# First-block attention per head group: vector-engine 32x32 transposes, row-tiled context matmuls, values staged through DRAM, and re-budgeted SBUF slots

A Trainium2 kernel in Tile, reviewed for correctness before it was run.

## The reference

~~~python
import numpy as np
import jax
import jax.numpy as jnp
def _softmax(x, axis=-1):
    return jax.nn.softmax(x, axis=axis)
def _gelu(x):
    return jax.nn.gelu(x, approximate=True)
def _silu(x):
    return jax.nn.silu(x)
def _sigmoid(x):
    return jax.nn.sigmoid(x)
def _layernorm(x, axis=-1, eps=1e-05):
    m = jnp.mean(x, axis=axis, keepdims=True)
    v = jnp.var(x, axis=axis, keepdims=True)
    return (x - m) / jnp.sqrt(v + eps)
def _scatter_add(tgt, idx, src, axis=0):
    return tgt.at[idx].add(src)
def _segment_sum(src, seg, n):
    return jax.ops.segment_sum(src, seg, n)
kernel_name = 'mk_recurrent_d1_jaxref_r8_f6554f'
def setup_inputs(seed: int=0):
    np.random.seed(seed)
    _w = jnp.asarray
    def _L0_attn_setup():
        import jax, jax.numpy as jnp
        import numpy as np
        B, L, D = (2, 256, 256)
        H, G, E = (16, 4, 128)
        KV = H // G
        OUT = D
        key = jax.random.key(seed)
        ks = jax.random.split(key, 12)
        s_in = 1.0 / np.sqrt(D)
        s_o = 1.0 / np.sqrt(H * E)
        return {'x': jax.random.normal(ks[0], (B, L, D), jnp.float32), 'Wq': jax.random.normal(ks[1], (D, H * E), jnp.float32) * s_in, 'bq': jnp.zeros((H * E,), jnp.float32), 'Wk': jax.random.normal(ks[2], (D, KV * E), jnp.float32) * s_in, 'bk': jnp.zeros((KV * E,), jnp.float32), 'Wv': jax.random.normal(ks[3], (D, KV * E), jnp.float32) * s_in, 'bv': jnp.zeros((KV * E,), jnp.float32), 'Wo': jax.random.normal(ks[4], (H * E, OUT), jnp.float32) * s_o, 'bo': jnp.zeros((OUT,), jnp.float32), 'gamma': jnp.ones((OUT,), jnp.float32), 'beta': jnp.zeros((OUT,), jnp.float32)}
    _L0_attn_in = _L0_attn_setup()
    def _L0_ffn_setup():
        import jax, jax.numpy as jnp
        import numpy as np
        HIDDEN = 256
        INTER = 1024
        BATCH, LOCAL_SEQ = (2, 512)
        key = jax.random.key(seed)
        k1, k2, k3 = jax.random.split(key, 3)
        h_shard = jax.random.normal(k1, (BATCH, LOCAL_SEQ, HIDDEN), dtype=jnp.float32)
        w_gate_up = jax.random.normal(k2, (2 * INTER, HIDDEN), dtype=jnp.float32) * 0.02
        w_down = jax.random.normal(k3, (HIDDEN, INTER), dtype=jnp.float32) * 0.02
        return {'h_shard': h_shard, 'w_gate_up': w_gate_up, 'w_down': w_down}
    _L0_ffn_in = _L0_ffn_setup()
    _d = {'L0_attn_x': _L0_attn_in['x'], 'L0_attn_Wq': _L0_attn_in['Wq'], 'L0_attn_bq': _L0_attn_in['bq'], 'L0_attn_Wk': _L0_attn_in['Wk'], 'L0_attn_bk': _L0_attn_in['bk'], 'L0_attn_Wv': _L0_attn_in['Wv'], 'L0_attn_bv': _L0_attn_in['bv'], 'L0_attn_Wo': _L0_attn_in['Wo'], 'L0_attn_bo': _L0_attn_in['bo'], 'L0_attn_gamma': _L0_attn_in['gamma'], 'L0_attn_beta': _L0_attn_in['beta'], 'L0_ffn_w_gate_up': _L0_ffn_in['w_gate_up'], 'L0_ffn_w_down': _L0_ffn_in['w_down']}
    _x0 = _d['L0_attn_x']
    _d['L0_attn_x'] = jax.random.normal(jax.random.fold_in(jax.random.key(seed), 1), (4, 512, 256), dtype=_x0.dtype)
    del _x0
    return _d
def reference(L0_attn_x, L0_attn_Wq, L0_attn_bq, L0_attn_Wk, L0_attn_bk, L0_attn_Wv, L0_attn_bv, L0_attn_Wo, L0_attn_bo, L0_attn_gamma, L0_attn_beta, L0_ffn_w_gate_up, L0_ffn_w_down):
    def _L0_attn_ref(x, Wq, bq, Wk, bk, Wv, bv, Wo, bo, gamma, beta):
        import jax, jax.numpy as jnp
        import numpy as np
        B, L, D = (2, 256, 256)
        H, G, E = (16, 4, 128)
        KV = H // G
        OUT = D
        b, l, _ = x.shape
        Q = (x @ Wq + bq).reshape(b, l, H, E)
        K = (x @ Wk + bk).reshape(b, l, KV, E)
        V = (x @ Wv + bv).reshape(b, l, KV, E)
        K = jnp.broadcast_to(K[:, :, None, :, :], (b, l, G, KV, E)).reshape(b, l, H, E)
        V = jnp.broadcast_to(V[:, :, None, :, :], (b, l, G, KV, E)).reshape(b, l, H, E)
        scores = jnp.einsum('blhe,bmhe->bhlm', Q, K) / np.sqrt(E).astype(np.float32)
        mask = jnp.triu(jnp.ones((l, l), jnp.float32), k=1) * -1000000000.0
        attn = jax.nn.softmax(scores + mask[None, None, :, :], axis=-1)
        ctx = jnp.einsum('bhlm,bmhe->blhe', attn, V).reshape(b, l, H * E)
        y = jax.nn.gelu(ctx @ Wo + bo, approximate=False)
        r = x + y
        mu = jnp.mean(r, axis=-1, keepdims=True)
        var = jnp.var(r, axis=-1, keepdims=True)
        return (r - mu) * jax.lax.rsqrt(var + 1e-05) * gamma + beta
    def _L0_ffn_ref(h_shard, w_gate_up, w_down):
        import jax, jax.numpy as jnp
        import numpy as np
        HIDDEN = 256
        INTER = 1024
        BATCH, LOCAL_SEQ = (2, 512)
        batch, local_seq, hidden = h_shard.shape
        gate_up = jnp.einsum('bsh,oh->bso', h_shard, w_gate_up)
        gate, up = jnp.split(gate_up, 2, axis=-1)
        h = jax.nn.silu(gate) * up
        out = jnp.einsum('bsi,hi->bsh', h, w_down)
        return out
    x = L0_attn_x
    xn = _layernorm(x, axis=-1)
    s = _L0_attn_ref(xn, L0_attn_Wq, L0_attn_bq, L0_attn_Wk, L0_attn_bk, L0_attn_Wv, L0_attn_bv, L0_attn_Wo, L0_attn_bo, L0_attn_gamma, L0_attn_beta)
    g = _silu(_L0_ffn_ref(xn, L0_ffn_w_gate_up, L0_ffn_w_down))
    x = x + s * g
    return x
_drawn_inputs = setup_inputs
def setup_inputs(seed=0):
    import zlib
    import numpy as np
    out = dict(_drawn_inputs(seed))
    spreads = {'L0_attn_bq': (0.0, 0.8),
     'L0_attn_bk': (0.0, 0.8),
     'L0_attn_bv': (0.0, 0.8),
     'L0_attn_bo': (0.0, 0.8),
     'L0_attn_gamma': (1.0, 0.6),
     'L0_attn_beta': (0.0, 0.8)}
    factors = {'L0_attn_Wq': 8.0,
     'L0_attn_Wk': 8.0,
     'L0_attn_Wv': 8.0,
     'L0_attn_Wo': 8.0,
     'L0_ffn_w_gate_up': 2.798}
    for name, (base, spread) in spreads.items():
        noise = np.random.default_rng([zlib.crc32(name.encode()), seed]).standard_normal(out[name].shape)
        drawn = base * np.exp(spread * noise) if base else spread * noise
        out[name] = jnp.asarray(drawn.astype(out[name].dtype))
    for name, factor in factors.items():
        out[name] = (out[name] * factor).astype(out[name].dtype)
    return out
~~~

## The kernel before

This version passed the check below.

~~~python
import math
from contextlib import ExitStack, contextmanager, nullcontext
import concourse.bass as bass
import concourse.tile as tile
from concourse import mybir
from concourse.bass import ds, ts
from concourse.masks import make_identity
from concourse._compat import with_exitstack
F32 = mybir.dt.float32
F32R = mybir.dt.float32r
AF = mybir.ActivationFunctionType
ALU = mybir.AluOpType
PSUM = bass.MemoryType.PSUM
DRAM = bass.MemoryType.DRAM
P = 128
EPS = 1e-5
S = 32
MASK = -1e9
HIGHEST = 3.4028235e38
TUNE = {'a0': 0.119, 'a1': 0.3, 's0': 0.673, 's1': 0.335, 't0': 0.293, 't1': 0.231, 'w0': 0.519, 'w1': 0.5, 'o0': -0.076, 'o1': 0.537, 'gelu_at': (0, 1), 'gelu_pos': 0.0, 'fin_g': 1, 'fin_pos': 0.616, 'gelu_behind': 'ctx', 'qd': (1, 2, 1, 0), 'l0': 0.295, 'l1': 0.095, 'l2': 0.234, 'end': {'tab': -1.229, 'T1': 0.136, 'W1': 0.362, 'T0': 0.1, 'W0': 1.019, 'Ob': 0.072, 'Obs': 0.05, 'O1': 0.6, 'O1s': 0, 'O0': 1.0199999999999998, 'key': 'ctx', 'keyb': 'pT', 'G3': 0.1, 'F3': 0.101, 'Gb': 0.5, 'Fb': 0.65, 'vec': True}}
@with_exitstack
def kernel_body(
    ctx: ExitStack,
    tc: tile.TileContext,
    x: bass.AP,
    wq: bass.AP,
    bqT: bass.AP,
    wk: bass.AP,
    bkT: bass.AP,
    wv: bass.AP,
    bvT: bass.AP,
    wo: bass.AP,
    bo: bass.AP,
    gamma: bass.AP,
    beta: bass.AP,
    wguT: bass.AP,
    wdT: bass.AP,
    out: bass.AP,
):
    nc = tc.nc
    B, L, D = x.shape
    E = bqT.shape[0]
    H = bqT.shape[1]
    KV = bkT.shape[1]
    G = H // KV
    INTER = wdT.shape[0]
    NT = L // P
    ND = D // P
    NI = INTER // P
    assert E == P and L == 512 and KV * E == 512 and G == 4 and ND == 2
    SCALE = 1.0 / math.sqrt(E)
    const = ctx.enter_context(tc.tile_pool(name="const", bufs=1))
    work = ctx.enter_context(tc.tile_pool(name="work", bufs=2))
    psum = ctx.enter_context(tc.tile_pool(name="psum", bufs=2, space=PSUM))
    dram = ctx.enter_context(tc.tile_pool(name="dram", bufs=1, space=DRAM))
    latest = {}
    @contextmanager
    def behind(*keys):
        with ExitStack() as stack:
            for k in keys:
                for ins in latest[k]:
                    stack.enter_context(tc.issue_after(ins.ins))
            yield
    def pair(tag, bufs, name, n=512):
        return work.tile([P, 2, n], F32R, tag=tag, bufs=bufs, name=name)
    def split_psum(dst, src, bias=None):
        hi, lo = dst[:, 0], dst[:, 1]
        if bias is None:
            first = nc.scalar.copy(hi, src)
            second = nc.vector.tensor_tensor(lo, src, hi.bitcast(F32), ALU.subtract)
        else:
            first = nc.scalar.activation(hi, src, AF.Identity, bias=bias)
            second = nc.vector.scalar_tensor_tensor(lo, src, bias, hi.bitcast(F32), ALU.add, ALU.subtract)
        return first, second
    def product(out_ap, lhs, rhs, first, last, **kw):
        nc.tensor.matmul(out_ap, lhs[0], rhs[0], start=first, stop=False, **kw)
        nc.tensor.matmul(out_ap, lhs[0], rhs[1], start=False, stop=False, **kw)
        nc.tensor.matmul(out_ap, lhs[1], rhs[0], start=False, stop=last, **kw)
    mhalf = const.tile([P, NT], F32, name="mhalf")
    nc.gpsimd.memset(mhalf, -0.5)
    warm = const.tile([P, 1], F32, name="warm")
    nc.scalar.activation(warm, mhalf[:, 0:1], AF.Silu)
    def split_sbuf(dst, src, hi_on, lo_on):
        if hi_on is nc.scalar:
            nc.scalar.copy(dst[0], src)
        else:
            hi_on.tensor_scalar(dst[0], src, 1.0, 1.0, ALU.mult, ALU.mult)
        lo_on.tensor_tensor(dst[1], src, dst[0].bitcast(F32), ALU.subtract)
    def load_w(name, views, hi_on=None, lo_on=None):
        st = work.tile([P, 1024], F32, tag="stage", bufs=2, name=f"st_{name}")
        at = 0
        for v in views:
            n = math.prod(v.shape[1:])
            dst = st[:, ds(at, n)]
            if len(v.shape) == 3:
                dst = dst.rearrange("p (a n) -> p a n", a=v.shape[1])
            nc.sync.dma_start(dst, v)
            at += n
        w = work.tile([P, 2, 1024], F32R, tag="w", bufs=10, name=f"w_{name}")
        n = 512
        for k in range(1024 // n):
            split_sbuf(
                (w[:, 0, ts(k, n)], w[:, 1, ts(k, n)]), st[:, ts(k, n)], hi_on or nc.gpsimd, lo_on or nc.gpsimd
            )
        return w
    p_tiles = [const.tile([P, NT, L], F32, name=f"p{k}") for k in range(2)]
    def clear(p, n):
        for t in range(NT - 1):
            nc.gpsimd.memset(p[:, t, ds(n - P + (t + 1) * S, P - (t + 1) * S)], 0.0)
    def load_x(b):
        if b < 2:
            t = work.tile([P, NT, D], F32, tag="xT", bufs=2, name=f"x_{b}")
        else:
            t = p_tiles[0][:, ts(b - 2, 2)].rearrange("p a n -> p (a n)").rearrange("p (t d) -> p t d", d=D)
        if b > 0:
            nc.sync.dma_start(t, x[b].rearrange("(t p) d -> p t d", p=P))
        return t
    gu_v = wguT.rearrange("(c p) (u f) -> c p u f", p=P, u=2)
    wd_v = wdT.rearrange("(f p) n -> p f n", p=P)
    wq_v = wq.rearrange("(c p) (r g e) -> c g p r e", p=P, r=G, g=KV)
    wo_v = wo.rearrange("(r g e) n -> g e r n", r=G, g=KV)
    xs = {0: load_x(0)}
    st_first = work.tile([P, ND, 2, 2, P], F32, tag="stage", bufs=2, name="st_gu0")
    def load_first(f):
        for c in range(ND):
            nc.sync.dma_start(st_first[:, c, :, f], gu_v[c][:, :, ts(f, P)])
    for t in range(0, NT, 2):
        for k in range(2):
            nc.sync.dma_start(xs[0][:, t + k], x[0, ts(t + k, P)])
        load_first(t // 2)
    w_first = work.tile([P, 2, 1024], F32R, tag="w", bufs=10, name="w_gu0")
    def split_first(f, lo_on=None):
        v = w_first.rearrange("p s (c u f n) -> p s c u f n", c=ND, u=2, f=2)
        for c in range(ND):
            split_sbuf((v[:, 0, c, :, f], v[:, 1, c, :, f]), st_first[:, c, :, f], nc.scalar, lo_on or nc.gpsimd)
    ident = const.tile([P, P], F32, name="ident")
    make_identity(nc, ident)
    warm_up = psum.tile([P, P], F32, tag="y0", bufs=1, name="warm_up")
    for _ in range(16):
        nc.tensor.transpose(warm_up, ident, ident)
    mv = const.tile([P, B, NT, 2], F32, name="mv")
    rstd = const.tile([P, B, NT], F32, name="rstd")
    def moments(dst, src, name):
        st = work.tile([P, nc.vector.BN_STATS_DIM], F32, tag="st", bufs=4, name=name)
        nc.vector.bn_stats(st, src)
        nc.vector.bn_aggr(dst, st)
    def inverse_root(dst, var):
        nc.vector.tensor_scalar(dst, var, EPS, 1.0, ALU.add, ALU.mult)
        nc.gpsimd.tensor_tensor(dst, dst, mhalf[:, : dst.shape[1]], ALU.pow)
    def stats(b, t0, t1):
        for t in range(t0, t1):
            moments(mv[:, b, t], xs[b][:, t], f"st_{b}_{t}")
        inverse_root(rstd[:, b, t0:t1], mv[:, b, t0:t1, 1])
    xT_dram = [dram.tile([P, ND, 2, L], F32, tag=f"xT{b}", name=f"xT_dram_{b}") for b in range(B)]
    fin_dram = [dram.tile([P, NT, 3, D], F32, tag=f"fin{b}", name=f"fin_dram_{b}") for b in range(B)]
    def normed(b, t):
        xn = work.tile([P, D], F32, tag="xn", bufs=2, name=f"xn_{b}_{t}")
        nc.vector.tensor_scalar(
            xn, xs[b][:, t], mv[:, b, t, 0:1], rstd[:, b, t : t + 1], ALU.subtract, ALU.mult
        )
        nc.sync.dma_start(fin_dram[b][:, t, 0], xn)
        return xn
    xT = {}
    def transposed(b, t):
        if t == 0:
            xT[b] = [pair("pt", 4, f"xT_{b}_{c}") for c in range(ND)]
        xn = [normed(b, t), normed(b, t + 1)]
        pt = psum.tile([P, ND, 2, P], F32, tag="t", bufs=2, name=f"pxt_{b}_{t}")
        for c in range(ND):
            for k in range(2):
                nc.tensor.transpose(pt[:, c, k], xn[k][:, ts(c, P)], ident)
        for c in range(ND):
            dst = xT[b][c][:, :, ds(t * P, 2 * P)]
            latest["xT"] = split_psum(dst, pt[:, c].rearrange("p k q -> p (k q)"))
        if t + 2 == NT:
            for c in range(ND):
                nc.sync.dma_start(xT_dram[b][:, c], xT[b][c].bitcast(F32))
    def reload(b):
        xT[b] = [pair("xT", 2, f"xT_{b}_{c}_again") for c in range(ND)]
        for c in range(ND):
            nc.sync.dma_start(xT[b][c].bitcast(F32), xT_dram[b][:, c])
    def x_pair(b, c):
        return xT[b][c][:, 0], xT[b][c][:, 1]
    stats(0, 0, 1)
    stats(0, 1, 2)
    stats(0, 2, 3)
    stats(0, 3, 4)
    transposed(0, 0)
    split_first(0)
    transposed(0, 2)
    split_first(1)
    wgu = [w_first]
    mask = const.tile([P, L], F32, name="mask")
    nc.gpsimd.memset(mask, 0.0)
    for r in range(G):
        nc.gpsimd.affine_select(
            out=mask[ts(r, S), ds(L - S, S)],
            in_=mask[ts(r, S), ds(L - S, S)],
            compare_op=ALU.is_ge,
            fill=MASK / SCALE,
            base=0,
            pattern=[[-1, S]],
            channel_multiplier=1,
        )
    for s in range(1, 4):
        with behind("xT"):
            wgu.append(
                load_w(
                    f"gu{s}",
                    [gu_v[c][:, :, ts(s, 256)] for c in range(ND)],
                    nc.scalar,
                    nc.gpsimd if s == 2 else nc.vector,
                )
            )
    for b in range(1, B):
        xs[b] = load_x(b)
    wd = [load_w(f"d{s}", [wd_v[:, ts(s, 4)]]) for s in range(2)]
    bq_sb = const.tile([P, H], F32, name="bq_sb")
    bk_sb = const.tile([P, KV], F32, name="bk_sb")
    bv_sb = const.tile([P, KV], F32, name="bv_sb")
    bo_sb = const.tile([P, D], F32, name="bo_sb")
    gb_sb = work.tile([P, 2, D], F32, tag="q0", bufs=2, name="gb_sb")
    gamma_sb, beta_sb = gb_sb[:, 0], gb_sb[:, 1]
    nc.sync.dma_start(gamma_sb, gamma.partition_broadcast(P))
    nc.sync.dma_start(beta_sb, beta.partition_broadcast(P))
    nc.sync.dma_start(bk_sb, bkT)
    nc.sync.dma_start(bq_sb, bqT)
    nc.sync.dma_start(bv_sb, bvT)
    nc.sync.dma_start(bo_sb, bo.partition_broadcast(P))
    ff_tags = [("s", 2), ("s", 2), ("t", 2), ("t", 2), ("mm", 1), ("c", 1)]
    def h_tiles(b):
        if b % 2 == 0 or b + 1 == B:
            for k in range(2 if b % 2 == 0 else 1):
                t = work.tile([P, G, 2, L], F32R, tag="q", bufs=2, name=f"hq_{b}_{k}")
                yield from (t[:, r] for r in range(G))
        else:
            yield from (pair("k", 4, f"hk_{b}_{k}") for k in range(4))
        if b % 2:
            yield from (pair("v", 5, f"hv_{b}_{k}") for k in range(4))
    n_ff = 0
    places = None
    inner = {}
    def gate_up(b, f):
        nonlocal n_ff, places
        ps = []
        w = wgu[f // 2]
        for u in range(2):
            tags = ff_tags if b + 1 < B else ff_tags[:4]
            tag, bufs = tags[n_ff % len(tags)]
            n_ff += 1
            ps.append(psum.tile([P, L], F32, tag=tag, bufs=bufs, name=f"pg_{b}_{f}_{u}"))
        parts = 2 if (b, f) == (0, 0) else 1
        n = L // parts
        for m in range(parts):
            for u in range(2):
                for c in range(ND):
                    at = c * 512 + u * 256 + (f % 2) * P
                    hi, lo = x_pair(b, c)
                    product(
                        ps[u][:, ts(m, n)],
                        (w[:, 0, ds(at, P)], w[:, 1, ds(at, P)]),
                        (hi[:, ts(m, n)], lo[:, ts(m, n)]),
                        m == 0 and c == 0,
                        c == ND - 1,
                        skip_group_check=parts > 1,
                    )
        h = work.tile([P, L], F32, tag="ctx", bufs=2, name=f"h_{b}_{f}")
        nc.scalar.activation(h, ps[0], AF.Silu)
        nc.vector.tensor_tensor(h, h, ps[1], ALU.mult)
        if f == 0:
            places = h_tiles(b)
        hT = next(places)
        nc.scalar.copy(hT[:, 0], h)
        nc.vector.tensor_tensor(hT[:, 1], h, hT[:, 0].bitcast(F32), ALU.subtract)
        inner[b, f] = hT
    def down(b, t):
        pd = psum.tile([P, D], F32, tag=f"y{t % 2}", bufs=1, name=f"pd_{b}_{t}")
        for f in range(NI):
            hT = inner[b, f][:, :, ts(t, P)]
            w = wd[f // 4][:, :, ts(f % 4, D)]
            product(pd, (hT[:, 0], hT[:, 1]), (w[:, 0], w[:, 1]), f == 0, f == NI - 1)
        g = work.tile([P, 3, D], F32, tag="gate", bufs=2, name=f"gate_{b}_{t}")
        latest.setdefault("gate", []).append(nc.scalar.activation(g[:, 0], pd, AF.Silu))
        eng = nc.gpsimd if b + 1 < B else nc.vector
        eng.tensor_tensor(g[:, 1], g[:, 0], gamma_sb, ALU.mult)
        eng.tensor_tensor(g[:, 2], g[:, 0], beta_sb, ALU.mult)
        eng.tensor_tensor(g[:, 2], g[:, 2], xs[b][:, t], ALU.add)
        nc.sync.dma_start(fin_dram[b][:, t, 1:], g[:, 1:])
    kT, vv, qT, probs, pT, ctxT = {}, {}, {}, {}, {}, {}
    wqs, wos = {}, {}
    q0, k0 = {}, {}
    banks = ["mm", "c"]
    def free_bank():
        banks.append(banks.pop(0))
        return banks[-1]
    def whole(dst, t):
        nc.gpsimd.tensor_tensor(dst, t[:, 0].bitcast(F32), t[:, 1].bitcast(F32), ALU.add)
    def keys(b, g):
        pk = psum.tile([P, L], F32, tag=free_bank(), bufs=1, name=f"pk_{b}_{g}")
        for c in range(ND):
            at = c * 512 + g * E
            product(pk, (wk_sb[:, 0, ds(at, E)], wk_sb[:, 1, ds(at, E)]), x_pair(b, c), c == 0, c == ND - 1)
        k = pair("k", 4, f"kT_{b}_{g}")
        split_psum(k, pk, bk_sb[:, g : g + 1])
        kT[b, g] = k
        k0[b, g] = work.tile([P, P], F32, tag="k0", bufs=2, name=f"k0_{b}_{g}")
        whole(k0[b, g], k[:, :, :P])
    def values(b, t):
        pv = psum.tile([P, KV * E], F32, tag=free_bank(), bufs=1, name=f"pv_{b}_{t}")
        for c in range(ND):
            xp = x_pair(b, c)
            product(
                pv,
                (xp[0][:, ts(t, P)], xp[1][:, ts(t, P)]),
                (wv_sb[:, 0, ts(c, 512)], wv_sb[:, 1, ts(c, 512)]),
                c == 0,
                c == ND - 1,
            )
        v = pair("v", 5, f"v_{b}_{t}")
        split_psum(v, pv)
        vv[b, t] = v
    def queries(b, g, r):
        h = r * KV + g
        pq = psum.tile([P, L], F32, tag=free_bank(), bufs=1, name=f"pq_{b}_{h}")
        w = wqs[g]
        for c in range(ND):
            at = c * 512 + r * E
            product(pq, (w[:, 0, ds(at, E)], w[:, 1, ds(at, E)]), x_pair(b, c), c == 0, c == ND - 1)
        if r == 0:
            qT[b, g] = work.tile([P, 2, L // S, G, S], F32R, tag="q", bufs=2, name=f"qT_{b}_{g}")
            q0[b, g] = work.tile([P, NT, G, S], F32, tag="q0", bufs=2, name=f"q0_{b}_{g}")
        q = qT[b, g][:, :, :, r]
        split_psum(q, pq.rearrange("p (t n) -> p t n", n=S), bq_sb[:, h : h + 1])
        whole(q0[b, g][:, :, r], q[:, :, :NT])
    def scores(b, g, i, t):
        n = (i + 1) * P
        seen = i * P + (t + 1) * S
        k = kT[b, g]
        if t == 0:
            if (b, g, i) in steps[-3:]:
                p = work.tile([P, NT, n], F32, tag="w", bufs=10, name=f"p_{b}_{g}_{i}")
                clear(p, n)
            else:
                p = p_tiles[steps.index((b, g, i)) % 2][:, :, L - n :]
            least = work.tile([P, NT], F32, tag="least", bufs=3, name=f"least_{b}_{g}_{i}")
            total = work.tile([P, NT], F32, tag="total", bufs=3, name=f"total_{b}_{g}_{i}")
            probs[b, g, i] = p, least, total
        p, least, total = probs[b, g, i]
        r = t
        ps = psum.tile([P, L], F32, tag="s", bufs=2, name=f"ps_{b}_{g}_{i}_{t}")
        if i == 0:
            q = q0[b, g][:, t].rearrange("p r n -> p (r n)")
            nc.tensor.matmul(ps[:, :seen], q, k0[b, g][:, :seen], start=True, stop=True)
        else:
            q = qT[b, g][:, :, i * NT + t].rearrange("p s r n -> p s (r n)")
            product(
                ps[:, :seen],
                (q[:, 0], q[:, 1]),
                (k[:, 0, :seen], k[:, 1, :seen]),
                True,
                True,
            )
        pr = p[:, t, :seen]
        nc.vector.tensor_tensor_reduce(
            pr,
            ps[:, :seen],
            mask[:, L - seen :],
            scale=-SCALE,
            scalar=HIGHEST,
            op0=ALU.add,
            op1=ALU.min,
            accum_out=least[:, r : r + 1],
        )
        with behind("gate") if (b, g, i) == (0, 0, 0) else nullcontext():
            exp = nc.scalar.activation(
                pr,
                pr,
                AF.Exp,
                bias=least[:, r : r + 1],
                scale=-1.0,
                accum_out=total[:, r : r + 1],
            )
        if r == 0:
            latest["exp"] = []
        latest["exp"].append(exp)
        if (b, g) == (B - 1, KV - 1):
            latest[f"exp{i}"] = latest["exp"]
        latest["dve"] = [nc.vector.reciprocal(total[:, r : r + 1], total[:, r : r + 1])]
        latest["pool"] = [nc.gpsimd.tensor_scalar(pr, pr, total[:, r : r + 1], 1.0, ALU.mult, ALU.mult)]
    def transposed_probs(b, g, i, j):
        p = probs[b, g, i][0]
        pt = psum.tile([P, G, NT, S], F32, tag="t", bufs=2, name=f"pt_{b}_{g}_{i}_{j}")
        for t in range(NT):
            nc.tensor.transpose(pt[:, :, t], p[:, t, ts(j, P)], ident)
        t = pair("pt", 4, f"pT_{b}_{g}_{i}_{j}")
        latest["pT"] = split_psum(t, pt.rearrange("p r t n -> p (r t n)"))[:1]
        pT[b, g, i, j] = t
    def weighted(b, g, i, j):
        if j == 0:
            tag = "mm" if (b, g, i) == steps[-1] else "c"
            ctxT[b, g, i] = psum.tile([P, G * P], F32, tag=tag, bufs=1, name=f"pc_{b}_{g}_{i}")
        pc = ctxT[b, g, i]
        t = pT.pop((b, g, i, j))
        v = vv[b, j][:, :, ts(g, E)]
        product(pc, (v[:, 0], v[:, 1]), (t[:, 0], t[:, 1]), j == 0, j == i)
        if j == i:
            c = pair("stage" if (b, g, i) == steps[-1] else "ctx", 2, f"ctxT_{b}_{g}_{i}")
            latest["ctx"] = split_psum(c, pc, bv_sb[:, g : g + 1])[:1]
            ctxT[b, g, i] = c
    acc, ys = {}, {}
    mv2 = const.tile([P, B, NT, 2], F32, name="mv2")
    def projected(b, g, i, r):
        first = g == 0 and r == 0 and i < 2
        if first:
            acc[b, i] = psum.tile([P, 2, D], F32, tag=f"y{i}", bufs=1, name=f"py_{b}_{i}")
        py = acc[b, i % 2][:, i // 2]
        c = ctxT[b, g, i]
        product(
            py,
            (c[:, 0, ts(r, P)], c[:, 1, ts(r, P)]),
            (wos[g][:, 0, ts(r, D)], wos[g][:, 1, ts(r, D)]),
            first,
            g == KV - 1 and r == G - 1,
            skip_group_check=True,
        )
        if g == KV - 1 and r == G - 1:
            if b not in ys:
                ys[b] = work.tile([P, NT, D], F32, tag="stage", bufs=2, name=f"y_{b}")
            nc.vector.tensor_tensor(ys[b][:, i], py, bo_sb, ALU.add)
    def activated(b, tiles):
        t0, t1 = min(tiles), max(tiles) + 1
        nc.scalar.activation(ys[b][:, t0:t1], ys[b][:, t0:t1], AF.Gelu)
    fin = {}
    def load_fin(b, t, tag="gate"):
        fin[b, t] = work.tile([P, 3, D], F32, tag=tag, bufs=2, name=f"fin_{b}_{t}")
        nc.sync.dma_start(fin[b, t], fin_dram[b][:, t])
    def finished(b, t, last):
        y = ys[b][:, t]
        f = fin.pop((b, t))
        (nc.vector if last else nc.gpsimd).tensor_tensor(y, y, f[:, 0], ALU.add)
        moments(mv2[:, b, t], y, f"st2_{b}_{t}")
        rs = work.tile([P, 1], F32, tag="rs2", name=f"rs2_{b}_{t}")
        inverse_root(rs, mv2[:, b, t, 1:2])
        nc.vector.scalar_tensor_tensor(y, y, mv2[:, b, t, 0:1], f[:, 1], ALU.subtract, ALU.mult)
        nc.vector.scalar_tensor_tensor(y, y, rs, f[:, 2], ALU.mult, ALU.add)
        nc.sync.dma_start(out[b].rearrange("(t p) d -> t p d", p=P)[t], y)
    for b in range(1, B):
        with behind("xT"):
            stats(b, 0, NT)
    wk_sb = load_w("k", [wk.rearrange("(c p) n -> p c n", p=P)])
    wv_sb = load_w("v", [wv.rearrange("(c p) n -> p c n", p=P)])
    def load_group(g, half=None):
        if half != 1:
            wqs[g] = load_w(f"q{g}", [wq_v[c, g] for c in range(ND)])
        if half != 0:
            wos[g] = load_w(f"o{g}", [wo_v[g]])
    load_group(0)
    steps = []
    for b in range(B):
        for g in range(KV):
            order = range(NT)
            if (b, g) == (B - 1, KV - 1):
                order = reversed(order)
            steps += [(b, g, i) for i in order]
    for b in range(B):
        for f in range(NI):
            gate_up(b, f)
            if b > 0 and f < NT:
                down(b - 1, f)
            if b + 1 < B:
                if f in (3, 5):
                    transposed(b + 1, f - 3)
                if b + 2 == B and f == NI - 1:
                    reload(0)
            elif f == 1:
                keys(0, 0)
            elif f < 2:
                pass
            elif f < 6:
                queries(0, 0, f - 2)
            elif f == 6:
                values(0, 0)
            else:
                keys(0, 1)
    for t in range(NT):
        down(B - 1, t)
    for p in p_tiles:
        clear(p, L)
    for r in range(G):
        scores(0, 0, 0, r)
        if r > 1:
            keys(0, r)
    values(0, 1)
    banks = ["mm"]
    load_group(1)
    def ahead(b, g, n):
        if g == 0 and n + 1 < NT and (b, n) != (0, 0):
            yield values, (b, n + 1)
        dist = TUNE.get("qd", (1, 1, 1, 1))
        mine = range(sum(dist[:n]), sum(dist[: n + 1]))
        if g + 1 < KV:
            for r in mine:
                yield queries, (b, g + 1, r)
        elif b + 1 < B:
            if n == 0:
                reload(b + 1)
            yield keys, (b + 1, n)
            for r in mine:
                yield queries, (b + 1, 0, r)
            if n == NT - 1:
                yield values, (b + 1, 0)
    def load_group_behind(g, half):
        with behind("pool"):
            load_group(g, half)
    def finished_behind(b, t):
        with behind("pool", "dve"):
            finished(b, t, False)
    def activated_behind(b, tiles):
        with behind(TUNE.get("gelu_behind", "ctx")):
            activated(b, tiles)
    for s, (b, g, i) in enumerate(steps[:-2]):
        n = s % NT
        chunks = []
        for m, (f, a) in enumerate(ahead(b, g, n)):
            pos = TUNE.get("a0", 0.01) + TUNE.get("a1", 0.3) * m
            chunks.append((min(pos, -1.0) if f is queries and n == NT - 1 else pos, f, a))
        for r in range(G):
            if s + 4 < len(steps):
                chunks.append((TUNE.get("s0", 0.05) + TUNE.get("s1", 0.17) * r, scores, steps[s + 1] + (r,)))
            elif s + 4 == len(steps):
                for m in range(1, 4):
                    chunks.append((TUNE.get("l0", 0.05) + TUNE.get("l1", 0.17) * r + TUNE.get("l2", 0.1) * m, scores, steps[s + m] + (r,)))
        for j in range(i + 1):
            chunks.append((TUNE.get("t0", 0.2) + TUNE.get("t1", 0.4) * j / (i + 1), transposed_probs, (b, g, i, j)))
            chunks.append((TUNE.get("w0", 0.45) + TUNE.get("w1", 0.5) * j / (i + 1), weighted, (b, g, i, j)))
        if s > 0:
            for r in range(G):
                chunks.append((TUNE.get("o0", 0.1) + TUNE.get("o1", 0.12) * r, projected, steps[s - 1] + (r,)))
        if b > 0:
            if (g, n) == TUNE.get("gelu_at", (0, NT - 1)):
                chunks.append((TUNE.get("gelu_pos", 0.0), activated_behind, (b - 1, range(NT))))
                chunks.append((0.2, load_fin, (b - 1, 0)))
            elif g == TUNE.get("fin_g", 1):
                if n + 1 < NT:
                    chunks.append((0.2, load_fin, (b - 1, n + 1)))
                chunks.append((TUNE.get("fin_pos", 0.7), finished_behind, (b - 1, n)))
        if b == 0 and g + 2 < KV and n in (1, 2):
            chunks.append((0.9, load_group_behind, (g + 2, n - 1)))
        for _, f, a in sorted(chunks, key=lambda c: c[0]):
            f(*a)
    third, before, s1, s0 = steps[-4:]
    for m, st in enumerate((third, before, s1, s0)):
        load_fin(B - 1, st[2], ("gate", "xT")[m // 2])
    def table():
        with behind(*(f"exp{i}" for i in range(NT))):
            nc.scalar.activation(warm, mhalf[:, 0:1], AF.Gelu)
    def activated_last(t, key):
        with behind(key):
            activated(B - 1, [t])
    E_ = TUNE.get("end", {})
    chunks = [(E_.get("tab", -1.0), table, ())]
    for j in range(s1[2] + 1):
        chunks.append((E_.get("T1", 0.0), transposed_probs, s1 + (j,)))
        chunks.append((E_.get("W1", 0.3), weighted, s1 + (j,)))
    for j in range(s0[2] + 1):
        chunks.append((E_.get("T0", 0.1), transposed_probs, s0 + (j,)))
        chunks.append((E_.get("W0", 0.4), weighted, s0 + (j,)))
    for r in range(G):
        chunks.append((E_.get("Ob", 0.2) + E_.get("Obs", 0.05) * r, projected, before + (r,)))
        chunks.append((E_.get("O1", 0.6) + E_.get("O1s", 0.0) * r, projected, s1 + (r,)))
        chunks.append((E_.get("O0", 0.7), projected, s0 + (r,)))
    key = E_.get("key", "exp0")
    chunks.append((E_.get("G3", 0.15), activated_last, (third[2], key)))
    chunks.append((E_.get("F3", 0.16), finished, (B - 1, third[2], False)))
    chunks.append((E_.get("Gb", 0.5), activated_last, (before[2], E_.get("keyb", "exp0"))))
    chunks.append((E_.get("Fb", 0.65), finished, (B - 1, before[2], False)))
    for _, f, a in sorted(chunks, key=lambda c: c[0]):
        f(*a)
    for _, _, t in (s1, s0):
        activated(B - 1, [t])
        finished(B - 1, t, E_.get("vec", True) or t == s0[2])
def kernel(
    L0_attn_x,
    L0_attn_Wq,
    L0_attn_bq,
    L0_attn_Wk,
    L0_attn_bk,
    L0_attn_Wv,
    L0_attn_bv,
    L0_attn_Wo,
    L0_attn_bo,
    L0_attn_gamma,
    L0_attn_beta,
    L0_ffn_w_gate_up,
    L0_ffn_w_down,
):
    import numpy as _np
    import concourse.bacc as _bacc
    from concourse.bass_utils import run_bass_kernel_spmd as _run
    given = {
        "x": L0_attn_x,
        "wq": L0_attn_Wq,
        "bqT": _np.asarray(L0_attn_bq).reshape(-1, P).T,
        "wk": L0_attn_Wk,
        "bkT": _np.asarray(L0_attn_bk).reshape(-1, P).T,
        "wv": L0_attn_Wv,
        "bvT": _np.asarray(L0_attn_bv).reshape(-1, P).T,
        "wo": L0_attn_Wo,
        "bo": L0_attn_bo,
        "gamma": L0_attn_gamma,
        "beta": L0_attn_beta,
        "wguT": _np.asarray(L0_ffn_w_gate_up).T,
        "wdT": _np.asarray(L0_ffn_w_down).T,
    }
    nc = _bacc.Bacc("TRN2", target_bir_lowering=False, num_devices=1, dynamic_dma_scratch_size=1024)
    arrays, args = {}, []
    for name, a in given.items():
        a = _np.ascontiguousarray(a)
        arrays[f"in_{name}_dram"] = a
        args.append(
            nc.dram_tensor(f"in_{name}_dram", a.shape, mybir.dt.from_np(a.dtype), kind="ExternalInput").ap()
        )
    shape = arrays["in_x_dram"].shape
    args.append(nc.dram_tensor("out_0_dram", shape, F32, kind="ExternalOutput").ap())
    with tile.TileContext(nc, schedule_with_timeline_sim=True) as tc:
        kernel_body(tc, *args)
    r = _run(nc, [arrays], core_ids=[0])
    return r.results[0]["out_0_dram"]
~~~

## The change

For the diagonal block `i == 0` of each head group except the last, the change replaces the PE transposes of the probabilities with VectorE 32x32 block transposes into the unused columns 0..127 of the probability buffer. The context product then runs as four concurrent K=32 row tiles, one per head of the group, and skips the causal zeros. The values of the first 128 keys are written to DRAM once per batch and read back replicated over the four partition quadrants as `vr`. The 4 KiB per partition that `vr` needs comes from cutting the `pt` tag from four buffers to three.

~~~diff
--- before.py
+++ after.py
@@ -162,9 +162,9 @@
         return xn
     xT = {}
     def transposed(b, t):
         if t == 0:
-            xT[b] = [pair("pt", 4, f"xT_{b}_{c}") for c in range(ND)]
+            xT[b] = [pair("pt", 3, f"xT_{b}_{c}") for c in range(ND)]
         xn = [normed(b, t), normed(b, t + 1)]
         pt = psum.tile([P, ND, 2, P], F32, tag="t", bufs=2, name=f"pxt_{b}_{t}")
         for c in range(ND):
             for k in range(2):
@@ -318,8 +318,16 @@
             )
         v = pair("v", 5, f"v_{b}_{t}")
         split_psum(v, pv)
         vv[b, t] = v
+        if t == 0:
+            nc.sync.dma_start(v_dram[b].rearrange("g p s e -> p s g e"), v.bitcast(F32).rearrange("p s (g e) -> p s g e", g=KV))
+    def values_beside(b, g):
+        vr[b, g] = work.tile([P, P // S, 2, E], F32R, tag="vr", bufs=1, name=f"vr_{b}_{g}")
+        for r in range(G):
+            nc.sync.dma_start(vr[b, g][ts(r, S)].bitcast(F32), v_dram[b][g].rearrange("(c k) s e -> k c s e", k=S))
+    vr = {}
+    v_dram = [dram.tile([KV, P, 2, E], F32, tag=f"v{b}", name=f"v_dram_{b}") for b in range(B)]
     def queries(b, g, r):
         h = r * KV + g
         pq = psum.tile([P, L], F32, tag=free_bank(), bufs=1, name=f"pq_{b}_{h}")
         w = wqs[g]
@@ -388,15 +396,53 @@
         latest["dve"] = [nc.vector.reciprocal(total[:, r : r + 1], total[:, r : r + 1])]
         latest["pool"] = [nc.gpsimd.tensor_scalar(pr, pr, total[:, r : r + 1], 1.0, ALU.mult, ALU.mult)]
     def transposed_probs(b, g, i, j):
         p = probs[b, g, i][0]
+        if i == 0 and (b, g, i) not in steps[-3:]:
+            u = p_tiles[steps.index((b, g, i)) % 2][:, :, :P]
+            for t in range(NT):
+                nc.vector.transpose(
+                    u.rearrange("p c (t q) -> p c t q", q=S)[:, : t + 1, t],
+                    p[:, t, : (t + 1) * S].rearrange("p (c k) -> p c k", k=S),
+                )
+            t = pair("pt", 3, f"pT_{b}_{g}_{i}_{j}")
+            hi, lo = (t[:, k].rearrange("p (c n) -> p c n", c=NT) for k in range(2))
+            nc.scalar.copy(hi, u)
+            nc.vector.tensor_tensor(lo, u, hi.bitcast(F32), ALU.subtract)
+            pT[b, g, i, j] = t
+            return
         pt = psum.tile([P, G, NT, S], F32, tag="t", bufs=2, name=f"pt_{b}_{g}_{i}_{j}")
         for t in range(NT):
             nc.tensor.transpose(pt[:, :, t], p[:, t, ts(j, P)], ident)
-        t = pair("pt", 4, f"pT_{b}_{g}_{i}_{j}")
+        t = pair("pt", 3, f"pT_{b}_{g}_{i}_{j}")
         latest["pT"] = split_psum(t, pt.rearrange("p r t n -> p (r t n)"))[:1]
         pT[b, g, i, j] = t
     def weighted(b, g, i, j):
+        if i == 0 and (b, g, i) not in steps[-3:]:
+            tags = [("c", 1), ("t", 2), ("t", 2), ("mm", 1)]
+            pcs = [
+                psum.tile([P, P], F32, tag=tag, bufs=bufs, name=f"pc_{b}_{g}_{i}_{r}") for r, (tag, bufs) in enumerate(tags)
+            ]
+            t = pT.pop((b, g, i, j)).rearrange("p k (c n) -> p k c n", c=NT)
+            v = vr[b, g]
+            for c in range(NT):
+                at = ds(c * S, P - c * S)
+                for a, d in ((0, 0), (0, 1), (1, 0)):
+                    for r in range(G):
+                        nc.tensor.matmul(
+                            pcs[r][:, at],
+                            v[ts(r, S), c, a],
+                            t[ts(r, S), d, c, at],
+                            start=c == 0 and a == d,
+                            stop=c == NT - 1 and a == 1,
+                            skip_group_check=True,
+                            tile_position=(r * S, 0),
+                        )
+            c = pair("ctx", 2, f"ctxT_{b}_{g}_{i}")
+            for r in range(G):
+                latest["ctx"] = split_psum(c[:, :, ts(r, P)], pcs[r], bv_sb[:, g : g + 1])[:1]
+            ctxT[b, g, i] = c
+            return
         if j == 0:
             tag = "mm" if (b, g, i) == steps[-1] else "c"
             ctxT[b, g, i] = psum.tile([P, G * P], F32, tag=tag, bufs=1, name=f"pc_{b}_{g}_{i}")
         pc = ctxT[b, g, i]
@@ -517,11 +563,16 @@
             finished(b, t, False)
     def activated_behind(b, tiles):
         with behind(TUNE.get("gelu_behind", "ctx")):
             activated(b, tiles)
+    values_beside(0, 0)
     for s, (b, g, i) in enumerate(steps[:-2]):
         n = s % NT
         chunks = []
+        if n == 2 and b * KV + g + 1 < B * KV:
+            chunks.append((0.9, values_beside, divmod(b * KV + g + 1, KV)) if g + 1 < KV else (0.9, lambda: None, ()))
+        if n == 0 and g == 0 and b > 0:
+            values_beside(b, 0)
         for m, (f, a) in enumerate(ahead(b, g, n)):
             pos = TUNE.get("a0", 0.01) + TUNE.get("a1", 0.3) * m
             chunks.append((min(pos, -1.0) if f is queries and n == NT - 1 else pos, f, a))
         for r in range(G):
~~~

## The check

The check is the build for the chip, then a run in the instruction-level simulator with its race detector on. The run must end, and the outputs must be finite and agree with the reference within bounds. The ways it can end:

A. it passes
B. a data race: two accesses to the same memory (SBUF, PSUM or DRAM) that nothing orders, a PSUM bank conflict among them
C. a semaphore race: a wait that different increments can meet, or an increment or clear that is not ordered with a wait and can change what the wait sees
D. deadlock or hang: instructions wait on each other for ever, whether the build finds the cycle, the simulator stops, or the run times out
E. NaN or inf turns up in an output or on the way
F. wrong values: finite, but they differ from the reference by more than the check allows
G. a read of memory that was never written or still holds another tile's data, or an access out of bounds
H. the build refuses the kernel: no space, an operand or instruction that the hardware rules do not allow, or a check of the builder such as low-precision accumulation
I. the chip stops the program with an error

## The review, before the run

**Block transposes.** For `i == 0`, `p` is columns 384..511 of the buffer and `u` is columns 0..127, so the two are disjoint. Every affected step index is a multiple of 4, so `u` always lies in `p_tiles[0]`. The loads of `x[2]` and `x[3]` fill that tile completely. The blocks of `u` with c > t are therefore stale but finite when `nc.scalar.copy(hi, u)` reads them. The matmuls skip them through `at = ds(c * S, P - c * S)`. The zero tails left by `clear` are untouched. Safe.

**Row-tiled product.** Partition r*32+k of `vr` holds key c*32+k, which matches `u`. The four `pcs` tiles lie in four banks, so no two row tiles share a bank. `start` is set once per bank, on the full 128 columns, and later `c` passes accumulate on subsets. The three hi/lo terms are complete, and the (r, query) column order is what `projected` expects. Safe.

**`vr` and `v_dram`.** `values(b, 0)` precedes each `values_beside(b, g)` in the code, and both ends are tiles whose accesses Tile tracks. With one buffer, the next load waits for the previous group's `weighted`. The load for the last group is never read, which is harmless. The float32 bitcast load into an F32R tile follows `reload`.

**SBUF space.** `vr` is 4*2*128*4 = 4096 bytes per partition. One `pt` pair is 2*512*4 = 4096 bytes. The net change is zero.

**`pt` slots in attention.** For `i == 3`, four `transposed_probs` (0.293 to 0.466) precede the first `weighted` (0.519). With three slots the fourth split waits for `weighted` j = 0, which does not depend on it. The end section needs exactly three. This stalls without a cycle.

**`pt` slots in the feed-forward phase.** This place deserves the least trust. `transposed` takes two `pt` tiles per batch. `transposed(1, 0)` runs after `gate_up(0, 3)`, while both `xT_0_*` tiles are read until `gate_up(0, 7)`. Four are live at once, and the tag now has three.
- `xT_1_0` takes the third slot. The first write of `xT_1_1` waits for an `xT_0_*` tile to be released, which comes only after the matmuls of `gate_up(0, 7)`.
- `pxt_1_0` (PSUM tag `t`, two slots) holds both `c` halves. Its `c = 1` half cannot be evacuated, so it keeps one `t` slot.
- `gate_up(0, 4)` has `n_ff` 8 and 9, giving tags `t`, `t`. It can pass through the one remaining slot, because Silu frees `ps[0]` before `ps[1]` is first written.
- `transposed(1, 2)`, after f = 5, puts `pxt_1_2` in that slot. Its `c = 1` half also targets `xT_1_1`, so it is stuck too.
- `gate_up(0, 6)` has `n_ff` 12 and 13, giving `s`, `s`, and proceeds.
- `gate_up(0, 7)` has `n_ff` 14 and 15, giving `t`, `t`. Both slots are held.

The cycle closes. `pg_0_7_0` waits for `pxt_1_0` or `pxt_1_2`; these wait for `xT_1_1`; that waits for an `xT_0_*` release; and that waits for `gate_up(0, 7)`. Tiles of one tag are first written in code order, so `pg_0_7_0` cannot pass ahead of `pxt_1_2`. With four buffers both pairs fitted exactly.

**Builder rules.** The rules for `nc.vector.transpose` and `tile_position` would fire earlier, while instructions are created. The `v_dram` store has a four-dimensional DRAM side (p, s, g, e with strides 256, 128, 32768, 1), while the existing weight loads have three dimensions each. A dimension limit there would refuse the kernel. `nc.vector.transpose` on three-dimensional float32 views and `tile_position` at row 96 are smaller doubts. The Trainium skill's TensorE page allows row tiles starting at 0, 32, 64 and 96.

A 6%, B 2%, C 1%, D 68%, E 1%, F 4%, G 2%, H 15%, I 1%

Forecast: D

## The result

The version deadlocked.

~~~text
DeadlockException: Deadlock detected!
Tile xT_0_0_again_1150 (needed by I-1152, InstDMACopy from kernel.py::181) is waiting for a slot of tag 'xT' of pool 'work' (bufs=2); all of that tag's slots are held by x_0_72, x_1_215.
Tile xT_1_1_410 (needed by I-424, InstTensorCopy from kernel.py::69) is waiting for a slot of tag 'pt' of pool 'work' (bufs=3); all of that tag's slots are held by xT_0_0_135, xT_0_1_136, xT_1_0_409.
Tile pg_0_7_0_501 (needed by I-503, InstMatmult from kernel.py::76) is waiting for a slot of tag 't' of pool 'psum' (bufs=2); all of that tag's slots are held by pxt_1_0_417, pxt_1_2_471.
Tile xn_2_2_781 (needed by I-782, InstTensorScalarPtr from kernel.py::158) is waiting for a slot of tag 'xn' of pool 'work' (bufs=2); all of that tag's slots are held by xn_2_0_726, xn_2_1_729.
Tile pd_0_2_642 (needed by I-643, InstMatmult from kernel.py::76) is waiting for a slot of tag 'y0' of pool 'psum' (bufs=1); all of that tag's slots are held by pd_0_0_540.
Tile pg_1_3_0_673 (needed by I-675, InstMatmult from kernel.py::76) is waiting for a slot of tag 'mm' of pool 'psum' (bufs=1); all of that tag's slots are held by pg_1_0_0_520.
Tile pg_1_3_1_674 (needed by I-681, InstMatmult from kernel.py::76) is waiting for a slot of tag 'c' of pool 'psum' (bufs=1); all of that tag's slots are held by pg_1_0_1_521.
Tile pd_0_3_693 (needed by I-694, InstMatmult from kernel.py::76) is waiting for a slot of tag 'y1' of pool 'psum' (bufs=1); all of that tag's slots are held by pd_0_1_591.
Tile pg_1_4_0_741 (needed by I-743, InstMatmult from kernel.py::76) is waiting for a slot of tag 's' of pool 'psum' (bufs=2); all of that tag's slots are held by pg_1_1_0_571, pg_1_1_1_572.
Tile w_q1_1705 (needed by I-1706, InstTensorScalarPtr from kernel.py::87) is waiting for a slot of tag 'w' of pool 'work' (bufs=10); all of that tag's slots are held by w_d0_221, w_d1_228, w_gu0_82, w_gu1_194, w_gu2_202, w_gu3_210, w_k_293, w_o0_315, w_q0_308, w_v_300.
Tile st_q2_1909 (needed by I-1910, InstDMACopy from kernel.py::97) is waiting for a slot of tag 'stage' of pool 'work' (bufs=2); all of that tag's slots are held by st_o1_1710, st_q1_1702.
If the tiles on a line above must be live at the same time, raise bufs= for their tag or give some of them another tag.
  line 676, in kernel: with tile.TileContext(nc, schedule_with_timeline_sim=True) as tc:
~~~

## The repair

A later version passed the same check. Against the failing version:

~~~diff
--- before.py
+++ after.py
@@ -163,7 +163,7 @@
     xT = {}
     def transposed(b, t):
         if t == 0:
-            xT[b] = [pair("pt", 3, f"xT_{b}_{c}") for c in range(ND)]
+            xT[b] = [pair("pt", 4, f"xT_{b}_{c}") for c in range(ND)]
         xn = [normed(b, t), normed(b, t + 1)]
         pt = psum.tile([P, ND, 2, P], F32, tag="t", bufs=2, name=f"pxt_{b}_{t}")
         for c in range(ND):
@@ -322,7 +322,7 @@
         if t == 0:
             nc.sync.dma_start(v_dram[b].rearrange("g p s e -> p s g e"), v.bitcast(F32).rearrange("p s (g e) -> p s g e", g=KV))
     def values_beside(b, g):
-        vr[b, g] = work.tile([P, P // S, 2, E], F32R, tag="vr", bufs=1, name=f"vr_{b}_{g}")
+        vr[b, g] = work.tile([P, P // S, 2, E], F32R, tag="pt", bufs=4, name=f"vr_{b}_{g}")
         for r in range(G):
             nc.sync.dma_start(vr[b, g][ts(r, S)].bitcast(F32), v_dram[b][g].rearrange("(c k) s e -> k c s e", k=S))
     vr = {}
@@ -404,7 +404,7 @@
                     u.rearrange("p c (t q) -> p c t q", q=S)[:, : t + 1, t],
                     p[:, t, : (t + 1) * S].rearrange("p (c k) -> p c k", k=S),
                 )
-            t = pair("pt", 3, f"pT_{b}_{g}_{i}_{j}")
+            t = pair("pt", 4, f"pT_{b}_{g}_{i}_{j}")
             hi, lo = (t[:, k].rearrange("p (c n) -> p c n", c=NT) for k in range(2))
             nc.scalar.copy(hi, u)
             nc.vector.tensor_tensor(lo, u, hi.bitcast(F32), ALU.subtract)
@@ -413,7 +413,7 @@
         pt = psum.tile([P, G, NT, S], F32, tag="t", bufs=2, name=f"pt_{b}_{g}_{i}_{j}")
         for t in range(NT):
             nc.tensor.transpose(pt[:, :, t], p[:, t, ts(j, P)], ident)
-        t = pair("pt", 3, f"pT_{b}_{g}_{i}_{j}")
+        t = pair("pt", 4, f"pT_{b}_{g}_{i}_{j}")
         latest["pT"] = split_psum(t, pt.rearrange("p r t n -> p (r t n)"))[:1]
         pT[b, g, i, j] = t
     def weighted(b, g, i, j):
~~~

## Which parts matter

Each of these was run through the same check:

- only the part of the repair at lines 166 to 166 (from `xT[b] = [pair("pt", 3, f"xT_{b}_{c}") for c in range(ND)]`) of the failing version: was refused by the build ("AssertionError: In a pool, same tags must have the same bufs, align_bytes and offset, but bufs 3 != 4 or align_bytes 32 != 32 or offset None != None for pt /   line 677, in kernel: kernel_body(tc, *args) /   line 601, in kernel_body: f(*a)")
- only the part of the repair at lines 325 to 325 (from `vr[b, g] = work.tile([P, P // S, 2, E], F32R, tag="vr", bufs=1, name=f`) of the failing version: was refused by the build ("AssertionError: In a pool, same tags must have the same bufs, align_bytes and offset, but bufs 4 != 3 or align_bytes 32 != 32 or offset None != None for pt /   line 677, in kernel: kernel_body(tc, *args) /   line 567, in kernel_body: values_beside(0, 0)")
- only the part of the repair at lines 407 to 407 (from `t = pair("pt", 3, f"pT_{b}_{g}_{i}_{j}")`) of the failing version: was refused by the build ("AssertionError: In a pool, same tags must have the same bufs, align_bytes and offset, but bufs 4 != 3 or align_bytes 32 != 32 or offset None != None for pt /   line 677, in kernel: kernel_body(tc, *args) /   line 601, in kernel_body: f(*a)")
- only the part of the repair at lines 416 to 416 (from `t = pair("pt", 3, f"pT_{b}_{g}_{i}_{j}")`) of the failing version: was refused by the build ("AssertionError: In a pool, same tags must have the same bufs, align_bytes and offset, but bufs 4 != 3 or align_bytes 32 != 32 or offset None != None for pt /   line 677, in kernel: kernel_body(tc, *args) /   line 601, in kernel_body: f(*a)")
- the repair without its part at lines 166 to 166 (from `xT[b] = [pair("pt", 3, f"xT_{b}_{c}") for c in range(ND)]`) of the failing version: was refused by the build ("AssertionError: In a pool, same tags must have the same bufs, align_bytes and offset, but bufs 4 != 3 or align_bytes 32 != 32 or offset None != None for pt /   line 677, in kernel: kernel_body(tc, *args) /   line 567, in kernel_body: values_beside(0, 0)")
- the repair without its part at lines 325 to 325 (from `vr[b, g] = work.tile([P, P // S, 2, E], F32R, tag="vr", bufs=1, name=f`) of the failing version: was refused by the build ("ValueError: Not enough space for pool "work" with 205.375 kb per partition, max_allocated=0 in MemoryType.SB. There was 202.84375 kb per partition left /   Pool allocated at kernel.py:53 /   line 677, in kernel: kernel_body(tc, *args)")

## Why

**The fault.** The change cuts the `pt` tag to three slots, including in `transposed`: `xT[b] = [pair("pt", 3, f"xT_{b}_{c}") for c in range(ND)]`. Each batch takes two `pt` tiles there, and two batches overlap. The pair of batch 0 is read by `gate_up(0, f)` through `x_pair` up to f = 7. The pair of batch 1 is first written by `transposed(1, 0)`, which the code places after `gate_up(0, 3)`. In code order four tiles are wanted at once, and there are three slots.

**Code order.**
1. `xT_0_0` and `xT_0_1` are filled. `gate_up(0, 0)` to `gate_up(0, 3)` read them.
2. `transposed(1, 0)` writes `pxt_1_0` (PSUM tag `t`, two slots). `xT_1_0` takes the third `pt` slot. The first write of `xT_1_1`, the copy of the `c = 1` half, has no slot.
3. `gate_up(0, 4)` and `gate_up(0, 5)` follow. The first uses `t` for both halves (`n_ff` 8 and 9) and gets through the one free slot.
4. `transposed(1, 2)` writes `pxt_1_2` into that slot. Its `c = 1` half also goes to `xT_1_1`.
5. `gate_up(0, 6)` uses tag `s`. `gate_up(0, 7)` has `n_ff` 14 and 15, so again `t`.

**The cycle.** `pg_0_7_0` comes after both `pxt` tiles in code order and waits for one of their slots. Neither can be released until its `c = 1` half is copied to `xT_1_1`. `xT_1_1` waits for `xT_0_0` or `xT_0_1` to be released. Both are still to be read by `gate_up(0, 7)`, whose first matmul is the waiter.

The tool prints both edges: `xT_1_1_410` against `xT_0_0_135, xT_0_1_136, xT_1_0_409`, and `pg_0_7_0_501` against `pxt_1_0_417, pxt_1_2_471`. The shared `t` tag turns a shortage into a deadlock. If the `t` tiles did not block `gate_up(0, 7)`, the missing `pt` slot would by this reasoning only delay batch 1 (not run).

**The other lines of the message.** By the code, several follow from the cycle. `pd_0_0` and `pd_0_1` cannot finish without the f = 7 product, so `pd_0_2` and `pd_0_3` wait. `pg_1_0_*` needs `xT_1_1`. `x_0` is still to be read by `down(0, t)`. The `w` and `stage` lines concern later weight loads and form no part of the cycle traced here.

**The repair.** The `pt` count returns to four, so both pairs fit and the cycle has no first edge. That is a cure: the resource is supplied and no check is switched off.

Moving `vr` to tag `pt` pays for it. Without that part, the build refuses for space: the pool needs 205.375 kb and 202.84375 kb are left. `vr` is 4 KiB per partition, the same as one `pt` tile, and `values_beside` is first called after the feed-forward phase, so it takes no slot from the two pairs.

The edits at lines 407 and 416 serve attention tiles and not the pairs that jam. They are needed because the builder demands one `bufs` per tag: each part alone was refused with that assertion, as was the repair without line 166.

**What is not settled.** No run isolates line 166, since the builder forbids mixed counts. That this line holds the shortage rests on the printed holders and the code. Whether the attention phase of the failing version would pass with three slots and a separate `vr` is not shown.

## On a chip

The exception is raised at build time, from the `with tile.TileContext(nc, schedule_with_timeline_sim=True) as tc:` line, so no program exists to load on a chip. If the same circular waits were emitted as semaphores, the engines would be expected to hang, since the Trainium skill's page "Debugging Trainium Hangs" lists an unsatisfiable set of waits as a cause of hangs; this was not run.

## The review in hindsight

The review was right. The deciding step was to follow the reduced tag to its other user: "Four are live at once, and the tag now has three." It did not stop at the attention code, where three slots look sufficient.

It also did not rest on the shortage alone. It numbered the PSUM tags by `n_ff` and found `gate_up(0, 7)` on `t` with "Both slots are held." The tool prints exactly those waiters and holders. It correctly let `gate_up(0, 4)` through the one free slot.

One reservation proved empty. The 15% for a builder refusal leaned on the four-dimensional DRAM side of the `v_dram` store. The failing run got through tracing to the scheduler, and the repaired version passed with that store, the row tiles and the vector transposes unchanged.

## What to carry to other kernels

When a change lowers `bufs` for a tag to free space, list every user of that tag across all phases and count the largest number of tiles live at once, not only in the phase being edited. Then check whether the source of a tile that must wait keeps a slot of another tag, here a PSUM bank, that the last reader of the old tiles needs; that turns a stall into a deadlock. When space is short, look for a tile of the same size whose lifetime misses the peak and let it share the tag. All tiles of one tag must state the same `bufs`, so such a change has to be made at every call.
